# Residual graph convolution in three passes over a dense adjacency matrix

A Trainium2 kernel in raw Bass, and a series of changes to it. Each change is traced through the code, then its result is given.

In the first pass the sync engine streams adjacency tiles through a ring of four slots, the vector engine turns each into byte marks and packs the marks into bits, and the tensor engine forms neighbour sums. The second and third passes walk PIECES: the vector engine unpacks the bits into ring slots as 8-bit floats, and the tensor engine multiplies them by the high and low halves of the node features and raises slot_used once per piece. Each step also issues one project, whose z_done releases the vector work on an earlier chunk (add_bias, finish_second or finish_third). Partial sums made ahead of time, during the first pass, go to DRAM and return through part_slot for sums_in. All order between engines and DMAs comes from counted semaphores, and a flag selects a general path at the end.

## The inputs

The reference program's inputs, by name, type and shape:

~~~text
x: float32 [8192, 128]
adj: float32 [8192, 8192]
L0_gnn_W: float32 [128, 128]
L0_gnn_b: float32 [128]
L1_gnn_W: float32 [128, 128]
L1_gnn_b: float32 [128]
~~~

## The kernel

This version passes the check below. Parts that the changes do not touch are left out, as marked.

~~~python
import numpy as np
import concourse.bass as bass
from concourse import mybir
from contextlib import ExitStack
F32 = mybir.dt.float32
I32 = mybir.dt.int32
ALU = mybir.AluOpType
ACT = mybir.ActivationFunctionType
AX = mybir.AxisListType
F16 = mybir.dt.float16
E4 = mybir.dt.float8e4
E5 = mybir.dt.float8e5
U8 = mybir.dt.uint8
U32 = mybir.dt.uint32
U16 = mybir.dt.uint16
P = 128
N = 8192
D = 128
NB = N // P
CW = 512
CB = CW // P
NC = N // CW
TB = 4
TC = NB // TB
RING = 4
EPS = 1e-5
MAGIC = float(0x5F3759DF)
HUGE = 3e38
UB = 2 * TB
UC = NB // UB
WORDS = CW // 4
GB = 2
GC = UC // GB
GT = GB * UB // TB
MARK_RING = 8
TILE = TB * CW
MARK = 16.0
MARK_WORD = 0x10101010
MARK_BIT = 4
ONE_LOG = 5
ONE = 2.0 ** -ONE_LOG
LO = 64.0
H_SCALE = 4096.0
BIT = {0: 3, 4: 2, 2: 1, 6: 0, 1: 7, 5: 6, 3: 5, 7: 4}
NORM_PARTS = [16, 16, 32]
H_PART = 8
SUM_BOUND = 93000.0
KEPT = 3
KEPT_AFTER = (4, 5, 5, 6, 7, 7, 8, 9, 9, 10, 11, 11)
COUNT_STEPS = 11
SUMS_OUT_AFTER = 2
PROJECT_AFTER = 4
BIAS_AFTER = 7
SIGMOID_AFTER = 8
GATE_AFTER = 10
HIGH_AFTER = 11
LOW_AFTER = 14
COUNT_FROM = 2
KEPT_UNPACK_AFTER = 4
EARLY_OUT_LAG = 8
SECOND_ORDER = (3, 0, 4, 1, 5, 2, 6, 15, 7, 14, 8, 13, 9, 12, 10, 11)
THIRD_UNITS = ((0, 1), (2, 3), (6, 7), (4, 5))
PART_SLOTS = 8
def second_pieces(n):
    if n < KEPT:
        return [((UC - 1,), False)]
    first = n - 1
    units = list(range(first // 2, UC))
    return [(tuple(units[a:a + 2]), a == 0 and first % 2 == 1) for a in range(0, len(units), 2)]
class Piece:
    def __init__(self, step, n, units, half):
        self.step, self.n, self.units, self.half = step, n, units, half
    def blocks(self):
        for g, u in enumerate(self.units):
            for k in range(TB if self.half and g == 0 else 0, UB):
                yield u * UB + k, g, k
PIECES = [Piece(k, n, units, half) for k, n in enumerate(SECOND_ORDER) for units, half in second_pieces(n)]
PIECES += [Piece(NC + n, n, units, False) for n in range(NC) for units in THIRD_UNITS]
FIRST_PIECE = [min(m for m, piece in enumerate(PIECES) if piece.step == k) for k in range(2 * NC)] + [len(PIECES)]
PART_RANK = {n: r for r, n in enumerate(n for n in SECOND_ORDER if n >= KEPT)}
MADE_AT = {n: k for k, n in enumerate(SECOND_ORDER)}
def chain(dve, step, start):
    count = [start]
    def link(ins):
        ins.then_inc(step, 1)
        count[0] = count[0] + 1
        dve.wait_ge(step, count[0])
    return link
RSQRT_STEPS = 11
SCALE_STEPS = 5 + RSQRT_STEPS
# ... lines 91 to 103 left out
    link(nc.vector.scalar_tensor_tensor(var, tot[:, :, 1], 1.0 / D, tmp, ALU.mult, ALU.add))
    link(nc.vector.tensor_scalar(var, var, EPS, None, ALU.add))
    rsqrt(nc, link, var, rstd, tmp)
class GeneralSignals:
    def __init__(self, sem):
        self.x_in = [sem(f"g_x_in{q}") for q in range(4)]
        self.tile_in = [sem(f"g_tile_in{s}") for s in range(RING)]
        self.tile_mm, self.tile_red, self.degstep = sem("g_tile_mm"), sem("g_tile_red"), sem("g_degstep")
        self.degacc_done, self.own_ready = sem("g_degacc_done"), sem("g_own_ready")
        self.nT_ready, self.z_done, self.zb_ready = sem("g_nT_ready"), sem("g_z_done"), sem("g_zb_ready")
        self.sig_ready, self.node_ready, self.gated = sem("g_sig_ready"), sem("g_node_ready"), sem("g_gated")
        self.xch_in = [sem("g_xch_in0"), sem("g_xch_in1")]
        self.xn_ready = sem("g_xn_ready")
# ... lines 117 to 123 left out
def program(nc, x, adj, w0, b0, w1t, b1, out):
# ... lines 125 to 128 left out
    with ctx:
        def sb(name, shape, dt=F32):
            return ctx.enter_context(nc.sbuf_tensor(name, shape, dt))
        def pb(name):
            return ctx.enter_context(nc.psum_tensor(name, [P, CW], F32))
        def sem(name):
            return ctx.enter_context(nc.semaphore(name))
        xn_dram = nc.dram_tensor("xn_scratch", [N, D], F32, kind="Internal").ap()
        part_dram = nc.dram_tensor("part_scratch", [(NC - KEPT) * P, CW], F32, kind="Internal").ap()
# ... lines 138 to 189 left out
        G = GeneralSignals(sem)
# ... lines 191 to 218 left out
        kept_v = kept_marks[:, :].bitcast(U32).rearrange("p (n q w) -> p n q w", n=KEPT, q=CB)
        def blocks(buf, first, n):
            return buf[:, bass.ds(first * D, n * D)]
        def hi_of(node, j, n=1):
            return node[:, j * D:(j + n) * D]
        def lo_of(node, j, n=1):
            return node[:, (NB + j) * D:(NB + j + n) * D]
        def b3(ap):
            return ap.rearrange("p (j d) -> p j d", d=D)
        def bias(which):
            return b_sb[:, which * D:(which + 1) * D].unsqueeze(1).to_broadcast([P, CB, D])
        def half(buf, par):
            return buf[:, par * CW:(par + 1) * CW]
        def slot(i):
            return ring[:, (i % RING) * TILE:(i % RING + 1) * TILE]
        def mark_tile(g):
            return marks[:, (g % MARK_RING) * TILE:(g % MARK_RING + 1) * TILE]
        def part_slot(n):
            q = PART_RANK[n] % PART_SLOTS
            return parts_in[:, q * CW:(q + 1) * CW]
        def unpack_bit(dst, src, k):
            shift = ALU.logical_shift_left if BIT[k] < MARK_BIT else ALU.logical_shift_right
            return nc.vector.tensor_scalar(dst, src, abs(MARK_BIT - BIT[k]), MARK_WORD, shift, ALU.bitwise_and)
        def branch(eng, fast, general):
            eng.wait_ge(flag_ready, 1)
            found = eng.value_load(flag[0:1, 0:1], min_val=0, max_val=1)
            with eng.If(found == 0):
                fast()
            with eng.Else():
                for par in range(2):
                    eng.wait_ge(out_done[par], 16 * NC // 2)
                general()
        def chunks(eng, body):
            body(0, 0)
            with eng.Fori(1, NC // 2) as turn:
                body(turn, 1)
        block = ctx.enter_context(nc.Block())
        @block.sync
        def _(sp):
            def load_x(a, n, arrived):
                sp.dma_start(b3(node_b[:, a * D:(a + n) * D]), x_v[:, a:a + n, :]).then_inc(arrived, 16)
            def load_tile(g):
                sp.dma_start(slot(g), adj_t[g, :, :]).then_inc(tile_in[g % RING], 16)
            load_x(0, NORM_PARTS[0], x_in[0])
            load_tile(0)
            sp.dma_start(w_sb[:, 0:D], w0).then_inc(w_in, 16)
            sp.dma_start(w_sb[:, D:2 * D], w1t).then_inc(w_in, 16)
            sp.dma_start(b_sb[:, 0:D], b0.to_broadcast([P, D])).then_inc(w_in, 16)
            sp.dma_start(b_sb[:, D:2 * D], b1.to_broadcast([P, D])).then_inc(w_in, 16)
            load_x(NORM_PARTS[0], NORM_PARTS[1], x_in[1])
            load_tile(1)
            load_tile(2)
            load_x(NORM_PARTS[0] + NORM_PARTS[1], NORM_PARTS[2], x_in[2])
            load_tile(3)
            for g in range(RING, NC * TC):
                sp.wait_ge(marked, g - RING + 1)
                sp.wait_ge(counted, g - RING + 1)
                load_tile(g)
            sp.wait_ge(tile_mm, NC * TC)
            sp.wait_ge(bits_ready, NC * GC)
            for k, n in enumerate(SECOND_ORDER):
                par = k % 2
                if k >= 2:
                    sp.wait_ge(xn_ready, k - 1)
                sp.dma_start(b3(half(xch, par)), x_v[:, n * CB:(n + 1) * CB, :]).then_inc(xch_in[par], 16)
                if n >= KEPT:
                    sp.wait_ge(part_out, 16 * (n - KEPT + 1))
                    before = [k2 for k2, n2 in enumerate(SECOND_ORDER) if n2 >= KEPT and PART_RANK[n2] == PART_RANK[n] - PART_SLOTS]
                    if before:
                        sp.wait_ge(nT_ready, NC + before[0] + 1)
                    sp.dma_start(part_slot(n), part_v[n - KEPT, :, :]).then_inc(part_in[PART_RANK[n] % PART_SLOTS], 16)
            for n in range(NC):
                par = n % 2
                if n < 2:
                    sp.wait_ge(xn_ready, NC - 1 + n)
                    sp.wait_ge(xn_out[0], 16 * NC // 2)
                    sp.wait_ge(xn_out[1], 16 * NC // 2)
                else:
                    sp.wait_ge(out_ready, n - 1)
                sp.dma_start(b3(half(xch, par)), xn_v[:, n * CB:(n + 1) * CB, :]).then_inc(xch_in[par], 16)
            def general():
                for q in range(4):
                    load_x(q * 16, 16, G.x_in[q])
                for p in range(3):
                    def body(turn, least):
                        first = least == 0
                        for par in range(2):
                            c = turn * 2 + par
                            for i in range(TC):
                                g = c * TC + i + NC * TC * p
                                if not (p == 0 and first and par == 0 and i < RING):
                                    sp.wait_ge(G.tile_mm, g - RING + 1)
                                    if p == 0 or (p == 1 and first and par == 0 and i < RING):
                                        sp.wait_ge(G.tile_red, g - RING + 1)
                                sp.dma_start(slot(i), adj_t[bass.ds(c * TC + i, 1), :, :].rearrange("o p n -> p (o n)")
                                             ).then_inc(G.tile_in[i % RING], 16)
                    chunks(sp, body)
            branch(sp, lambda: sp.wait_ge(flag_ready, 1), general)
        @block.gpsimd
        def _(pool):
            nc.gpsimd.memset(ident[:, :], 0.0).then_inc(ident_zero, 1)
            pool.wait_ge(ident_zero, 1)
            nc.gpsimd.affine_select(out=ident[:, :], in_=ident[:, :], compare_op=ALU.not_equal, fill=1.0, base=0,
# ... lines 322 to 330 left out
            def general():
                def body(turn, least):
                    for par in range(2):
                        c = turn * 2 + par
                        if least == 0:
                            pool.wait_ge(G.node_ready, 2 * NC)
                        else:
                            pool.wait_ge(G.neigh_done, c - 1)
                        nc.gpsimd.tensor_copy(half(own, par), blocks(node_a, c * CB, CB)).then_inc(G.own_ready, 1)
                chunks(pool, body)
            branch(pool, lambda: pool.wait_ge(flag_ready, 1), general)
        @block.tensor
        def _(pe):
            def settle():
                pe.sem_inc(settled, 1)
            def project(t, w):
                pe.wait_ge(nT_ready, t + 1)
                if t > 2 * NC:
                    pe.wait_ge(out_ready, t - 2 * NC)
                elif t > 0:
                    pe.wait_ge(zb_ready, t)
                settle()
                for b in range(CB):
                    o = (t % 2) * CW + b * P
                    last = nc.tensor.matmul(z_ps[:, b * D:(b + 1) * D], nT[:, o:o + P], w, start=True, stop=True)
                last.then_inc(z_done, 1)
            def degree_columns(t):
                pe.wait_ge(counted16, t + 1)
                if t > 0:
                    pe.wait_ge(deg_done, t)
                for b in range(CB):
                    last = nc.tensor.matmul(deg_ps[:, b:b + 1], count16[:, b * P:(b + 1) * P], ones16[:, :], start=True, stop=True)
                last.then_inc(dcol_done, 1)
# ... lines 364 to 379 left out
            for c in range(NC):
# ... lines 381 to 383 left out
                for i in range(TC):
# ... lines 385 to 395 left out
                    if c >= 2 and i <= c - 2:
# ... lines 397 to 399 left out
                        if i == 0 and c > KEPT:
                            pe.wait_ge(early_ready, c - KEPT)
                            settle()
                        last = early(c, i, m)
                    last.then_inc(tile_mm, 1)
                    if c == 0 and i == 12:
                        pe.wait_ge(wsq_ready, 1)
                        nc.tensor.matmul(wsum_ps, ones[:, :], wsq, start=True, stop=True).then_inc(wsum_done, 1)
                    if c == 1 and i == 7:
                        pe.wait_ge(s_ready, 1)
                        nc.tensor.matmul(scol_ps, s_row[:, :], first_row[:, :], start=True, stop=True).then_inc(s_col_done, 1)
                    if c >= 1 and i == PROJECT_AFTER:
                        project(c - 1, w_sb[:, 0:D])
# ... lines 413 to 423 left out
            for m, piece in enumerate(PIECES):
# ... lines 425 to 430 left out
                if k == NC + 6 and first_of_step:
                    pe.wait_ge(differ_ready, 1)
                    nc.tensor.matmul(differ_ps, ones[:, :], flag_f[:, :], start=True, stop=True).then_inc(differ_sum, 1)
                pe.wait_ge(unpacked, m + 1)
                if first_of_step and k >= 2:
                    pe.wait_ge(nT_ready, NC + k - 1)
                settle()
                piece_blocks = list(piece.blocks())
                for at, (j, g, k8) in enumerate(piece_blocks):
                    if k == 0 and j % CB == 0 and j // CB >= NC - 2:
                        pe.wait_ge(node_ready, j // CB + 1)
                        settle()
                    if k == NC and j % CB == 0:
                        pe.wait_ge(node2_ready, MADE_AT[j // CB] + 1)
                        settle()
                    o = (g * UB + k8) * CW
                    byte = slot(m).bitcast(U8)[:, o:o + CW]
                    opens = first_of_step and at == 0 and not (second and n < KEPT)
                    closes = last_of_step and at == len(piece_blocks) - 1
                    nc.tensor.matmul(into[:, :], hi_of(node, j), byte.bitcast(E4), start=opens, stop=False)
                    last = nc.tensor.matmul(into[:, :], lo_of(node, j), byte.bitcast(low), start=False, stop=closes)
                    if first_of_step and at == 6:
                        project(NC + k - 1, w_sb[:, 0:D] if k <= NC else w_sb[:, D:2 * D])
                        if k == 0:
                            degree_columns(NC - 2)
                    if m == 2 and at == 6:
                        degree_columns(NC - 1)
                last.then_inc(slot_used, 1)
            project(3 * NC - 1, w_sb[:, D:2 * D])
            def general():
                def g_project(t, par, p, first):
                    pe.wait_ge(G.nT_ready, t + 1)
                    if not (first and p == 0):
                        pe.wait_ge(G.zb_ready, t)
                    w = w_sb[:, 0:D] if p < 2 else w_sb[:, D:2 * D]
                    for b in range(CB):
                        last = nc.tensor.matmul(z_ps[:, b * D:(b + 1) * D], nT[:, par * CW + b * P:par * CW + (b + 1) * P], w,
                                                start=True, stop=True)
                    last.then_inc(G.z_done, 1)
                    if p == 0:
                        pe.wait_ge(G.degacc_done, t + 1)
                        if not first:
                            pe.wait_ge(G.deg_done, t)
                        for b in range(CB):
                            last = nc.tensor.matmul(deg_ps[:, b:b + 1], degacc[:, par * CW + b * P:par * CW + (b + 1) * P],
                                                    ones[:, 0:1], start=True, stop=True)
                        last.then_inc(G.dcol_done, 1)
                for p in range(3):
                    h = node_b if p == 1 else node_a
                    def body(turn, least):
                        first = least == 0
                        for par in range(2):
                            c = turn * 2 + par
                            t = c + NC * p
                            for i in range(TC):
                                pe.wait_ge(G.tile_in[i % RING], 16 * (t * (TC // RING) + i // RING + 1))
                                if p == 0 and first and par == 0 and i % 4 == 0:
                                    pe.wait_ge(G.h_ready, i // 4 + 1)
                                if p > 0 and first and par == 0:
                                    pe.wait_ge(G.node_ready, NC * (p - 1) + i + 1)
                                for q in range(TB):
                                    j = i * TB + q
                                    last = nc.tensor.matmul(acc_ps[par][:, :], h[:, j * D:(j + 1) * D], slot(i)[:, q * CW:(q + 1) * CW],
                                                            start=(j == 0), stop=(j == NB - 1 and p < 2))
                                last.then_inc(G.tile_mm, 1)
                                if i == 1 and not (first and par == 0 and p == 0):
                                    g_project(t - 1, 1 - par, p - 1 if first and par == 0 else p, first and p == 0 and par == 1)
                            if p == 2:
                                pe.wait_ge(G.own_ready, c + 1)
                                for b in range(CB):
                                    o = par * CW + b * D
                                    last = nc.tensor.matmul(acc_ps[par][:, b * P:(b + 1) * P], own[:, o:o + D], ident[:, :],
                                                            start=False, stop=(b == CB - 1))
                                last.then_inc(G.neigh_done, 1)
                    chunks(pe, body)
                g_project(3 * NC - 1, 1, 2, False)
            branch(pe, lambda: pe.wait_ge(flag_ready, 1), general)
        @block.scalar
        def _(act):
            def make_h(part):
                first = part * H_PART
                act.wait_ge(ln_ready, 1 + [sum(NORM_PARTS[:q + 1]) > first for q in range(len(NORM_PARTS))].index(True))
                for j in range(first, first + H_PART):
                    last = nc.scalar.activation(blocks(node_b, j, 1), blocks(node_b, j, 1), ACT.Relu,
                                                bias=nmr[:, j:j + 1], scale=rstd[:, j:j + 1])
                last.then_inc(hy_ready, 1)
            def sums_out(t):
                act.wait_ge(tile_mm, (t + 1) * TC)
                if t >= 2:
                    act.wait_ge(z_done, t - 1)
                nc.scalar.mul(half(nT, t % 2), acc_ps[t % 2][:, :], 1 / (ONE * H_SCALE)).then_inc(nT_ready, 1)
            def early_out(c):
                act.wait_ge(tile_mm, c * TC + c - 1)
                if c == KEPT:
                    act.wait_ge(alpha_ready, 1)
                else:
                    act.wait_ge(part_out, 16 * (c - KEPT))
                nc.scalar.activation(stage[:, :], early_ps[:, :], ACT.Identity, scale=alpha[:, 0:1]).then_inc(early_ready, 1)
                act.wait_ge(early_ready, c - KEPT + 1)
                act.dma_start(part_v[c - KEPT, :, :], stage[:, :]).then_inc(part_out, 16)
            def sigmoid(t):
                act.wait_ge(zb_ready, t + 1)
                nc.scalar.activation(sig[:, :], zb[:, :], ACT.Sigmoid).then_inc(sig_ready, 1)
            def high_part(c):
                act.wait_ge(yn_ready, c + 1)
                nc.scalar.mul(hi_of(node_b16, c * CB, CB), y[:, :], -1 / LO).then_inc(hi_ready, 1)
# ... lines 537 to 592 left out
            def general():
                for q in range(4):
                    act.wait_ge(G.ln_ready, q + 1)
                    for j in range(q * 16, q * 16 + 16):
                        last = nc.scalar.activation(blocks(node_a, j, 1), blocks(node_b, j, 1), ACT.Relu,
                                                    bias=nmr[:, j:j + 1], scale=rstd[:, j:j + 1])
                    last.then_inc(G.h_ready, 1)
                for p in range(3):
                    def body(turn, least):
                        first = least == 0
                        for par in range(2):
                            c = turn * 2 + par
                            t = c + NC * p
                            if p == 1 and not first:
                                act.wait_ge(G.xn_ready, c - 1)
                            if p == 2 and first:
                                act.wait_ge(G.xn_ready, NC - 1 + par)
                            if p == 2 and not first:
                                act.wait_ge(G.xb_ready, c - 1)
                            if p == 2 and first and par == 0:
                                act.wait_ge(G.xn_out[0], 16 * NC // 2)
                                act.wait_ge(G.xn_out[1], 16 * NC // 2)
                            if p > 0:
                                src = x_v if p == 1 else xn_v
                                act.dma_start(b3(half(xch, par)), src[:, bass.ds(c * CB, CB), :]).then_inc(G.xch_in[par], 16)
                            if p == 2:
                                act.wait_ge(G.neigh_done, c + 1)
                            else:
                                act.wait_ge(G.tile_mm, TC * (t + 1))
                            nc.scalar.copy(half(nT, par), acc_ps[par][:, :]).then_inc(G.nT_ready, 1)
                            if p < 2:
                                act.wait_ge(G.zb_ready, t + 1)
                                nc.scalar.activation(sig[:, :], zb[:, :], ACT.Sigmoid).then_inc(G.sig_ready, 1)
                            if p == 1:
                                act.wait_ge(G.stats_ready, c + 1)
                                for b in range(CB):
                                    o = par * CW + b * D
                                    last = nc.scalar.activation(blocks(node_a, c * CB + b, 1), xnew[:, o:o + D],
                                                                ACT.Relu, bias=nmr[:, b:b + 1], scale=rstd[:, b:b + 1])
                                last.then_inc(G.node_ready, 1)
                                act.wait_ge(G.xn_ready, c + 1)
                                act.dma_start(xn_v[:, bass.ds(c * CB, CB), :], b3(half(xnew, par))).then_inc(G.xn_out[par], 16)
                            if p == 2:
                                act.wait_ge(G.out_ready, c + 1)
                                act.dma_start(out_v[:, bass.ds(c * CB, CB), :], b3(half(xnew, par))).then_inc(G.out_done[par], 16)
                    chunks(act, body)
                for par in range(2):
                    act.wait_ge(G.out_done[par], 16 * NC // 2)
            branch(act, fast, general)
        @block.vector
        def _(dve):
# ... lines 644 to 656 left out
            def first_norm(part):
                norm((ln_stat, ln_step, ln_ready), x_in[part], part, sum(NORM_PARTS[:part]), NORM_PARTS[part], H_SCALE)
            def h_low(part):
                dve.wait_ge(hhi_ready, part + 1)
                nc.vector.tensor_tensor(lo_of(node_a16, part * H_PART, H_PART), blocks(node_b, part * H_PART, H_PART),
                                        hi_of(node_a16, part * H_PART, H_PART), ALU.subtract).then_inc(h_ready, 1)
            def mark(g):
                dve.wait_ge(tile_in[g % RING], 16 * (g // RING + 1))
                if g >= MARK_RING:
                    dve.wait_ge(tile_mm, g - MARK_RING + 1)
                nc.vector.tensor_scalar(mark_tile(g), slot(g), 1.0, MARK, ALU.is_equal, ALU.mult).then_inc(marked, 1)
            def pack_half(r):
                first = (r * GT % MARK_RING) * TILE
                m = marks[:, first:first + GT * TILE].bitcast(U32).rearrange("p (g h w) -> p g h w", g=GB, h=2)
                dve.wait_ge(marked, (r + 1) * GT)
                nc.vector.scalar_tensor_tensor(pack4.rearrange("p (g w) -> p g w", g=GB), m[:, :, 0, :], 1, m[:, :, 1, :],
                                               ALU.logical_shift_left, ALU.bitwise_or).then_inc(pack4_ready, 1)
            def pack_again(r):
                dve.wait_ge(pack4_ready, r + 1)
                p4 = pack4.rearrange("p (g h w) -> p g h w", g=GB, h=2)
                nc.vector.scalar_tensor_tensor(pack2.rearrange("p (g w) -> p g w", g=GB), p4[:, :, 0, :], 2, p4[:, :, 1, :],
                                               ALU.logical_shift_left, ALU.bitwise_or).then_inc(pack2_ready, 1)
            def pack_last(r):
                dve.wait_ge(pack2_ready, r + 1)
                p2 = pack2.rearrange("p (g h w) -> p g h w", g=GB, h=2)
                nc.vector.scalar_tensor_tensor(bits_v[:, r // GC, r % GC * GB:(r % GC + 1) * GB, :], p2[:, :, 0, :], 4, p2[:, :, 1, :],
                                               ALU.logical_shift_right, ALU.bitwise_or).then_inc(bits_ready, 1)
            def count_one(c, step):
                link = chain(dve, count_step, COUNT_STEPS * c + step)
                src = bits[:, c * UC * WORDS:(c + 1) * UC * WORDS]
                a, b, n4, n2, n1 = count_a, count_b, 4 * WORDS, 2 * WORDS, WORDS
                def fields(to, of, shift, mask):
                    if shift:
                        link(nc.vector.tensor_scalar(to, of, shift, mask, ALU.logical_shift_right, ALU.bitwise_and))
                    else:
                        link(nc.vector.tensor_scalar(to, of, mask, None, ALU.bitwise_and))
                def plus(to, of, z, op=ALU.add):
                    link(nc.vector.tensor_tensor(to.bitcast(U16), of.bitcast(U16), z.bitcast(U16), op))
                if step == 0:
# ... lines 696 to 722 left out
            def degrees(c):
                dve.wait_ge(dcol_done, c + 1)
                nc.vector.tensor_scalar(deg[:, c * CB:(c + 1) * CB], deg_ps, 1.0, None, ALU.add).then_inc(deg_done, 1)
# ... lines 726 to 733 left out
            def add_bias(t):
                dve.wait_ge(z_done, t + 1)
                if t > 0:
                    dve.wait_ge(sig_ready, t)
                nc.vector.tensor_tensor(b3(zb[:, :]), b3(z_ps[:, :]), bias(0), ALU.add).then_inc(zb_ready, 1)
# ... lines 739 to 742 left out
            def gate(c):
                dve.wait_ge(zs_ready, c + 1)
                dve.wait_ge(sig_ready, c + 1)
                nc.vector.scalar_tensor_tensor(y[:, :], y[:, :], -LO, sig[:, :], ALU.mult, ALU.mult).then_inc(yn_ready, 1)
            def low_part(c):
                dve.wait_ge(hi_ready, c + 1)
                nc.vector.scalar_tensor_tensor(lo_of(node_b16, c * CB, CB), hi_of(node_b16, c * CB, CB), -LO, y[:, :],
                                               ALU.mult, ALU.subtract).then_inc(node_ready, 1)
            def feature_scales():
                link = chain(dve, bound_step, 0)
                dve.wait_ge(wsum_done, 1)
                link(nc.vector.tensor_scalar(wsq, wsum_ps, 1e-30, None, ALU.add))
                rsqrt(nc, link, wsq, bound, wtmp)
                link(nc.vector.tensor_tensor(bound, bound, wsq, ALU.mult))
                link(nc.vector.scalar_tensor_tensor(wtmp, b_sb[:, 0:D], -1.0, b_sb[:, 0:D], ALU.mult, ALU.max))
                link(nc.vector.scalar_tensor_tensor(bound, bound, SUM_BOUND, wtmp, ALU.mult, ALU.add))
                link(nc.vector.tensor_scalar(bound, bound, 1e-18, None, ALU.max))
                link(nc.vector.tensor_scalar(bound.bitcast(I32), bound.bitcast(I32), 0x7F800000, None, ALU.bitwise_and))
                nc.vector.tensor_scalar(s_row[:, :].bitcast(I32), bound.bitcast(I32), -1.0, float((127 + 127 + 14) << 23),
                                        ALU.mult, ALU.add).then_inc(s_ready, 1)
                dve.wait_ge(s_ready, 1)
            def scale_back():
# ... lines 765 to 767 left out
                nc.vector.tensor_scalar(alpha[:, :].bitcast(I32), alpha[:, :].bitcast(I32), -1.0,
                                        float((127 + 127 + ONE_LOG) << 23), ALU.mult, ALU.add).then_inc(alpha_ready, 1)
            nc.vector.memset(ones[:, :], 1.0).then_inc(ones_set, 1)
            nc.vector.memset(ones16[:, :], 1.0).then_inc(ones_set, 1)
# ... lines 772 to 775 left out
            for c in range(NC):
                for i in range(TC):
# ... lines 778 to 789 left out
                        pack_half(r)
                    if c == 0 and i == 9:
                        dve.wait_ge(w_in, 64)
                        nc.vector.tensor_tensor(wsq, w_sb[:, 0:D], w_sb[:, 0:D], ALU.mult).then_inc(wsq_ready, 1)
                    if c == 0 and i == 10:
                        dve.wait_ge(ident_set, 1)
                        nc.vector.tensor_scalar(ident8[:, :], ident[:, :], ONE, None, ALU.mult, saturate=False).then_inc(ident8_set, 1)
                    if c == 1 and i == 3:
                        feature_scales()
                    if c == 1 and i == 9:
                        scale_back()
                    if c >= 2 and i == KEPT_UNPACK_AFTER:
                        kept_unpack(c)
# ... lines 803 to 814 left out
                    if c >= 1 and i == COUNT_FROM + COUNT_STEPS:
                        count_columns(c - 1)
            def unpack(m):
                piece = PIECES[m]
                if m >= RING:
                    dve.wait_ge(slot_used, m - RING + 1)
                to = slot(m).bitcast(U32).rearrange("p (g k w) -> p g k w", g=GB, k=UB)
                a, n = piece.units[0], len(piece.units)
                for k in range(UB):
                    skip = 1 if piece.half and k < TB else 0
                    if skip < n:
                        last = unpack_bit(to[:, skip:n, k, :], bits_v[:, piece.n, a + skip:a + n, :], k)
                if piece.step >= NC and piece.n // 2 in piece.units:
                    own_node(m, piece, last)
                else:
                    last.then_inc(unpacked, 1)
            def own_node(m, piece, last):
                last.then_inc(own_unpacked, 1)
                dve.wait_ge(own_unpacked, piece.n + 1)
                first = (piece.units.index(piece.n // 2) * UB + piece.n % 2 * CB) * CW
                to = slot(m).bitcast(E4)
                three = to[:, first:first + 3 * (CW + P)].rearrange("p (q w) -> p q w", q=3)[:, :, 0:P]
                fourth = to[:, first + 3 * (CW + P):first + 3 * (CW + P) + P]
                nc.vector.tensor_tensor(three, three, ident8[:, :].unsqueeze(1).to_broadcast([P, 3, P]), ALU.add, saturate=False)
                nc.vector.tensor_tensor(fourth, fourth, ident8[:, :], ALU.add, saturate=False).then_inc(unpacked, 1)
            def sums_in(k):
                n, par = SECOND_ORDER[k], k % 2
                dve.wait_ge(slot_used, FIRST_PIECE[k + 1])
                if n < KEPT:
                    nc.vector.tensor_scalar(half(nT, par), kept_ps[n][:, :], alpha[:, 0:1], None, ALU.mult).then_inc(nT_ready, 1)
                else:
                    dve.wait_ge(part_in[PART_RANK[n] % PART_SLOTS], 16 * (PART_RANK[n] // PART_SLOTS + 1))
                    nc.vector.scalar_tensor_tensor(half(nT, par), acc_ps[par][:, :], alpha[:, 0:1], part_slot(n),
                                                   ALU.mult, ALU.add).then_inc(nT_ready, 1)
            def finish_second(k):
                n, par, t = SECOND_ORDER[k], k % 2, NC + k
                xn = half(xnew, par)
                add_bias(t)
                dve.wait_ge(sig_ready, t + 1)
                nc.vector.tensor_tensor(zb[:, :], zb[:, :], sig[:, :], ALU.mult).then_inc(gated, 1)
                dve.wait_ge(gated, k + 1)
                dve.wait_ge(xch_in[par], 16 * (k // 2 + 1))
                if k >= 2:
                    dve.wait_ge(xn_out[par], 16 * (k // 2))
                nc.vector.tensor_tensor(xn, half(xch, par), zb[:, :], ALU.add).then_inc(xn_ready, 1)
                dve.wait_ge(xn_ready, k + 1)
                for b in range(CB):
                    last = nc.vector.bn_stats(stats[:, b * 6:b * 6 + 6], xn[:, b * D:(b + 1) * D])
                last.then_inc(stat_done, 1)
                dve.wait_ge(stat_done, k + 1)
                if k > 0:
                    dve.wait_ge(y2_ready, k)
                norm_scales(nc, chain(dve, scale_step, k * SCALE_STEPS), stats[:, 0:6 * CB], mv[:, 0:2 * CB],
                            var[:, 0:CB], rstd[:, 0:CB], tmp[:, 0:CB])
                nc.vector.scalar_tensor_tensor(rstd[:, 0:CB], rstd[:, 0:CB], H_SCALE, dinv[:, n * CB:(n + 1) * CB],
                                               ALU.mult, ALU.mult).then_inc(rs_done, 1)
                dve.wait_ge(rs_done, k + 1)
                twice_mean = mv[:, 0:2 * CB].rearrange("p (j s) -> p j s", s=2)[:, :, 0]
                nc.vector.scalar_tensor_tensor(nmr[:, 0:CB], twice_mean, -0.5, rstd[:, 0:CB], ALU.mult, ALU.mult).then_inc(stats_ready, 1)
            def prepare_out(n):
                par = n % 2
                dve.wait_ge(xch_in[par], 16 * (NC // 2 + n // 2 + 1))
                nc.vector.tensor_tensor(b3(half(xch, par)), b3(half(xch, par)), bias(1), ALU.add).then_inc(xb_ready, 1)
            def finish_third(n):
                par = n % 2
                dve.wait_ge(z_done, 2 * NC + n + 1)
                dve.wait_ge(xb_ready, n + 1)
                if n < 2:
                    dve.wait_ge(xn_out[par], 16 * NC // 2)
                    dve.wait_ge(y2_ready, NC)
                else:
                    dve.wait_ge(out_done[par], 16 * (n // 2))
                for b in range(CB):
                    o = par * CW + b * D
                    last = nc.vector.scalar_tensor_tensor(xnew[:, o:o + D], z_ps[:, b * D:(b + 1) * D],
                                                          dinv[:, n * CB + b:n * CB + b + 1], xch[:, o:o + D], ALU.mult, ALU.add)
                last.then_inc(out_ready, 1)
            def compare_counts():
# ... lines 893 to 896 left out
                link(nc.vector.tensor_tensor(differ[:, :], nz_chunk[:, :], one_count[:, :], ALU.not_equal))
                nc.vector.tensor_reduce(flag_f[:, :], differ[:, :], AX.X, ALU.max).then_inc(differ_ready, 1)
            last = NC * GC - 1
            pack_again(last)
# ... lines 901 to 908 left out
            scale_z(NC - 1)
            degrees(NC - 2)
            count_columns(NC - 1)
            gate(NC - 1)
            unpack(RING - 1)
            low_part(NC - 1)
            made = RING
            for k in range(2 * NC):
                if k == 0:
                    degrees(NC - 1)
                    dve.wait_ge(deg_done, NC)
                    rsqrt(nc, chain(dve, dinv_step, 0), deg[:, :], dinv[:, :], tmp[:, :])
                elif k <= NC:
                    finish_second(k - 1)
                else:
                    finish_third(k - 1 - NC)
                while made < min(len(PIECES), FIRST_PIECE[k + 1] + RING - 1):
                    if made == FIRST_PIECE[NC]:
                        dve.wait_ge(ident8_set, 1)
                    unpack(made)
                    made += 1
                if k < NC:
                    sums_in(k)
                else:
                    prepare_out(k - NC)
                if k == NC + 3:
                    compare_counts()
                if k == NC + 8:
                    dve.wait_ge(differ_sum, 1)
                    nc.vector.tensor_scalar(flag[:, :], differ_ps, 0.0, None, ALU.is_gt).then_inc(flag_ready, 1)
            finish_third(NC - 1)
            def general():
                for q in range(4):
                    norm((G.ln_stat, G.ln_step, G.ln_ready), G.x_in[q], q, q * 16, 16, 1.0)
                for p in range(3):
                    def body(turn, least):
                        first = least == 0
                        for par in range(2):
                            c = turn * 2 + par
                            t = c + NC * p
                            if p == 0:
                                acc = half(degacc, par)
                                for i in range(TC):
                                    g = c * TC + i
                                    dve.wait_ge(G.tile_in[i % RING], 16 * (c * (TC // RING) + i // RING + 1))
                                    if i == 0 and not first:
                                        dve.wait_ge(G.dcol_done, c - 1)
                                    til = slot(i).rearrange("p (q n) -> p n q", q=TB)
                                    nc.vector.tensor_reduce(acc if i == 0 else degtile, til, AX.X, ALU.add).then_inc(G.tile_red, 1)
                                    dve.wait_ge(G.tile_red, g + 1)
                                    if i > 0:
                                        last = nc.vector.tensor_tensor(acc, acc, degtile, ALU.add)
                                        last.then_inc(G.degacc_done if i == TC - 1 else G.degstep, 1)
                                        if i < TC - 1:
                                            dve.wait_ge(G.degstep, c * (TC - 2) + i)
                                dve.wait_ge(G.z_done, c + 1)
                                nc.vector.tensor_tensor(b3(zb[:, :]), b3(z_ps[:, :]), bias(0), ALU.add).then_inc(G.zb_ready, 1)
                                dve.wait_ge(G.dcol_done, c + 1)
                                nc.vector.tensor_scalar(deg[:, bass.ds(c * CB, CB)], deg_ps, 1.0, None, ALU.add).then_inc(G.deg_done, 1)
                                dve.wait_ge(G.sig_ready, c + 1)
                                nc.vector.tensor_tensor(blocks(node_b, c * CB, CB), zb[:, :], sig[:, :], ALU.mult).then_inc(G.node_ready, 1)
                                continue
                            zb3, z3, x_c, xn = b3(zb[:, :]), b3(z_ps[:, :]), half(xch, par), half(xnew, par)
                            dve.wait_ge(G.z_done, t + 1)
                            if p == 1:
                                nc.vector.tensor_tensor(zb3, z3, bias(0), ALU.add).then_inc(G.zb_ready, 1)
                                dve.wait_ge(G.sig_ready, t + 1)
                                nc.vector.tensor_tensor(zb[:, :], zb[:, :], sig[:, :], ALU.mult).then_inc(G.gated, 1)
                                dve.wait_ge(G.gated, c + 1)
                                dve.wait_ge(G.xch_in[par], 16 * turn + 16)
                                if not first:
                                    dve.wait_ge(G.xn_out[par], 16 * turn)
                                nc.vector.tensor_tensor(xn, x_c, zb[:, :], ALU.add).then_inc(G.xn_ready, 1)
                                dve.wait_ge(G.xn_ready, c + 1)
                                for b in range(CB):
# ... lines 984 to 1020 left out
def kernel(x, adj, L0_gnn_W, L0_gnn_b, L1_gnn_W, L1_gnn_b):
# ... lines 1022 to 1033 left out
    args = [nc.dram_tensor(k, a.shape, mybir.dt.from_np(a.dtype), kind="ExternalInput").ap() for k, a in arrays.items()]
    out = nc.dram_tensor("out", (N, D), F32, kind="ExternalOutput").ap()
# ... lines 1036 to 1039 left out
~~~

## The check

Each version is built for the chip and then run in the instruction-level simulator with its race detector on. The run must end, and the outputs must be finite and agree with the reference within bounds. A version can fail by a data race (a PSUM bank conflict among them), a semaphore race, a deadlock, NaN or inf, wrong values, a read of memory that it has not written, or a refusal by the build. The simulator fills memory that was never written with NaN and refuses most reads of bytes that still belong to an earlier tile.

## Change 1, to the kernel above

~~~diff
--- before.py
+++ after.py
@@ -835,8 +835,8 @@
                 to = slot(m).bitcast(E4)
                 three = to[:, first:first + 3 * (CW + P)].rearrange("p (q w) -> p q w", q=3)[:, :, 0:P]
                 fourth = to[:, first + 3 * (CW + P):first + 3 * (CW + P) + P]
-                nc.vector.tensor_tensor(three, three, ident8[:, :].unsqueeze(1).to_broadcast([P, 3, P]), ALU.add, saturate=False)
-                nc.vector.tensor_tensor(fourth, fourth, ident8[:, :], ALU.add, saturate=False).then_inc(unpacked, 1)
+                nc.vector.tensor_tensor(three, three, ident8[:, :].unsqueeze(1).to_broadcast([P, 3, P]), ALU.add, saturate=True)
+                nc.vector.tensor_tensor(fourth, fourth, ident8[:, :], ALU.add, saturate=True).then_inc(unpacked, 1)
             def sums_in(k):
                 n, par = SECOND_ORDER[k], k % 2
                 dve.wait_ge(slot_used, FIRST_PIECE[k + 1])
~~~

The two additions of ident8 into the unpacked bytes in own_node now convert their results to the 8-bit float with saturation on. Two things are to be checked: whether every sum written to three and fourth lies in the range where both settings give the same byte, and whether those bytes still mean the intended values when the matmuls read them as E4 and as low.

`unpack_bit` ends in a bitwise_and with `MARK_WORD`, so every byte in `three` and `fourth` is 0x00 or 0x10 before the addition. The kernel takes 0x10 as `ONE`, 2 to the -5: in E4 that byte has exponent field 2 and mantissa 0. `ident8` holds 0 or `ONE`. The possible sums are therefore 0, 2^-5 and 2^-4, whose bytes are 0x00, 0x10 and 0x18. The largest has exponent field 3 of a 4-bit field, each is exactly representable, and none is infinite or NaN. Saturation acts on results beyond the top of the format, so both settings write the same byte in every position.

The matmuls read these bytes through `byte.bitcast(E4)` and `byte.bitcast(low)`. Both are views that convert nothing, so the meaning depends only on the stored byte. In E4 the diagonal gains exactly 2^-5, the weight of one edge. The `low` view receives the byte that saturate=False would have stored, so its product is the same number too. `unpacked` still fires on the second addition.

Verdict: it passes the check.

Result: the version passed the check.

## Change 2, to the kernel above

~~~diff
--- before.py
+++ after.py
@@ -793,7 +793,7 @@
                         nc.vector.tensor_tensor(wsq, w_sb[:, 0:D], w_sb[:, 0:D], ALU.mult).then_inc(wsq_ready, 1)
                     if c == 0 and i == 10:
                         dve.wait_ge(ident_set, 1)
-                        nc.vector.tensor_scalar(ident8[:, :], ident[:, :], ONE, None, ALU.mult, saturate=False).then_inc(ident8_set, 1)
+                        nc.vector.tensor_scalar(ident8[:, :], ident[:, :], ONE, None, ALU.mult, saturate=True).then_inc(ident8_set, 1)
                     if c == 1 and i == 3:
                         feature_scales()
                     if c == 1 and i == 9:
~~~

The scaling of ident by ONE into the 8-bit ident8 now converts with saturation on. Two things are to be checked: whether the zeros and the ONE entries written to ident8 have the same bytes under either setting, and whether the additions in own_node, which keep saturate=False, still yield the intended diagonal values from ident8.

`ident` is cleared by `memset(ident[:, :], 0.0)` and given `fill=1.0` by the affine_select, so it contains zeros and ones, and `dve.wait_ge(ident_set, 1)` stands before it is read. Multiplying by `ONE` leaves 0 or 2^-5. In E4 these are the bytes 0x00 and 0x10, the second with exponent field 2 and mantissa 0. Both are exact and far below the top exponent field of 15. Saturation alters only results beyond the format's range, so `ident8` gets the same bytes with it on or off.

In `own_node` the other addend comes from `unpack_bit`, whose bitwise_and with `MARK_WORD` leaves 0x00 or 0x10, that is 0 or 2^-5. Off the diagonal of each 128-column block the byte is unchanged, since `ident8` is 0 there. On the diagonal the sum is 2^-5 or 2^-4, bytes 0x10 and 0x18, exact and in range, so saturate=False has nothing to overflow. The wait on `ident8_set` at `FIRST_PIECE[NC]` puts the scaling before the first addition. Every diagonal entry gains exactly `ONE`.

Verdict: it passes the check.

Result: the version passed the check.

## Change 3, to the kernel above

~~~diff
--- before.py
+++ after.py
@@ -57,7 +57,7 @@
 LOW_AFTER = 14
 COUNT_FROM = 2
 KEPT_UNPACK_AFTER = 4
-EARLY_OUT_LAG = 8
+EARLY_OUT_LAG = 2
 SECOND_ORDER = (3, 0, 4, 1, 5, 2, 6, 15, 7, 14, 8, 13, 9, 12, 10, 11)
 THIRD_UNITS = ((0, 1), (2, 3), (6, 7), (4, 5))
 PART_SLOTS = 8
@@ -78,6 +78,14 @@
 PIECES += [Piece(NC + n, n, units, False) for n in range(NC) for units in THIRD_UNITS]
 FIRST_PIECE = [min(m for m, piece in enumerate(PIECES) if piece.step == k) for k in range(2 * NC)] + [len(PIECES)]
 PART_RANK = {n: r for r, n in enumerate(n for n in SECOND_ORDER if n >= KEPT)}
+def project_blocks():
+    sizes = [sum(len(list(piece.blocks())) for piece in PIECES if piece.step == k) for k in range(2 * NC)]
+    at = [6]
+    for k in range(1, 2 * NC):
+        at.append(min(max(6, PROJECT_GAP - (sizes[k - 1] - at[k - 1])), sizes[k] - 2))
+    return at
+PROJECT_GAP = 28
+PROJECT_BLOCK = project_blocks()
 MADE_AT = {n: k for k, n in enumerate(SECOND_ORDER)}
 def chain(dve, step, start):
     count = [start]
@@ -436,6 +444,8 @@
                     pe.wait_ge(nT_ready, NC + k - 1)
                 settle()
                 piece_blocks = list(piece.blocks())
+                if first_of_step:
+                    of_step = 0
                 for at, (j, g, k8) in enumerate(piece_blocks):
                     if k == 0 and j % CB == 0 and j // CB >= NC - 2:
                         pe.wait_ge(node_ready, j // CB + 1)
@@ -449,7 +459,7 @@
                     closes = last_of_step and at == len(piece_blocks) - 1
                     nc.tensor.matmul(into[:, :], hi_of(node, j), byte.bitcast(E4), start=opens, stop=False)
                     last = nc.tensor.matmul(into[:, :], lo_of(node, j), byte.bitcast(low), start=False, stop=closes)
-                    if first_of_step and at == 6:
+                    if of_step == PROJECT_BLOCK[k]:
                         project(NC + k - 1, w_sb[:, 0:D] if k <= NC else w_sb[:, D:2 * D])
                         if k == 0:
                             degree_columns(NC - 2)
~~~

The projection of each step is now issued where of_step equals PROJECT_BLOCK[k], and EARLY_OUT_LAG drops from 8 to 2. Two things are to be checked: whether of_step equals PROJECT_BLOCK[k] at exactly one block of every step, so that each z_done arrives, and whether early_out at the shorter lag awaits only tile_mm counts that the tensor engine can reach by then.

`of_step` is set to 0 at a step's first piece, and the diff adds no statement that advances it. Every entry of `PROJECT_BLOCK` is at least 6, since the smallest step has 8 blocks and min(6, 8 - 2) is 6. The comparison is thus false at every block. The chunk loop issues project(0) to project(14), so `z_done` stops at 15. For chunk 15 `add_bias` waits for `z_done` 16, which project(15) in step 0 would bring. `zb_ready` therefore never reaches 16, sigmoid(15) on the scalar engine stays parked, and gate(NC - 1) would lack `sig_ready` 16.

The tensor engine gets no further than degree_columns(NC - 1) in piece 2: it waits for `counted16` 16 from count_columns(NC - 1), which stands behind `scale_z(NC - 1)` on the stopped vector queue. The final project lies after all pieces. The circle is closed. degree_columns(NC - 2) is lost by the same condition, but its consumer comes later. early_out(c) awaits `tile_mm` c * TC + c - 1, at most 254, all counts of the chunk loop and none of step 0.

Verdict: it deadlocks.

Result: the version deadlocked.

~~~text
DeadlockException: Deadlock detected!
simulate(): machine quiescent with 20 timeline(s) still parked — deadlock:
  core 0 I-11766: parked on SemWait { wait: SyncWait { sync_type: semaphore, id: 178, ant_name: Some("zb_ready"), wait_mode: sem_ge_imm, wait_value: Some(16), wait_reg: None }, receive_overhead_ns: 8 }
  core 0 I-11768: parked on DeviceAcquire { device: Engine { engine: Activation, component: WAIT_STAGE }, role: OTHER, parts: DeviceParts { mask: 65535, mode: 0 } }
  core 0 I-11770: parked on DeviceAcquire { device: Engine { engine: Activation, component: WAIT_STAGE }, role: OTHER, parts: DeviceParts { mask: 65535, mode: 0 } }
  core 0 I-11772: parked on DeviceAcquire { device: Engine { engine: Activation, component: WAIT_STAGE }, role: OTHER, parts: DeviceParts { mask: 65535, mode: 0 } }
[cut]
~~~

## Change 4, to the kernel above

~~~diff
--- before.py
+++ after.py
@@ -32,7 +32,7 @@
 GB = 2
 GC = UC // GB
 GT = GB * UB // TB
-MARK_RING = 8
+MARK_RING = 4
 TILE = TB * CW
 MARK = 16.0
 MARK_WORD = 0x10101010
@@ -57,10 +57,10 @@
 LOW_AFTER = 14
 COUNT_FROM = 2
 KEPT_UNPACK_AFTER = 4
-EARLY_OUT_LAG = 8
+EARLY_OUT_LAG = 2
 SECOND_ORDER = (3, 0, 4, 1, 5, 2, 6, 15, 7, 14, 8, 13, 9, 12, 10, 11)
 THIRD_UNITS = ((0, 1), (2, 3), (6, 7), (4, 5))
-PART_SLOTS = 8
+PART_SLOTS = 4
 def second_pieces(n):
     if n < KEPT:
         return [((UC - 1,), False)]
~~~

MARK_RING and PART_SLOTS are each halved to 4, and EARLY_OUT_LAG drops from 8 to 2. Two things are to be checked: whether pack_half has finished reading its GT mark tiles before mark writes those tiles again, and whether each load into part_slot waits for the sums_in that read the slot's previous contents, without a circular wait.

With `MARK_RING` at 4, `first` in pack_half is r * 4 % 4 = 0 for every r, and GT * TILE spans the whole ring: pack_half(0) reads mark tiles 0 to 3. mark(4) writes `mark_tile(4)`, which is tile 0 again. Its waits are `tile_in[0]` at 32 and, since g >= MARK_RING, `tile_mm` at 1. The first orders the adjacency load, the second the tensor engine's use of tile 0. Neither says that pack_half(0) has finished; its signal is `pack4_ready`, which `pack_again` awaits. Both instructions are on the vector engine, but the Trainium skill's VectorE page calls the drain between two of them a start-to-start gap and no fence. The write to `marks` is unordered against the earlier read, a data race at the first reuse of the ring.

For `part_slot`, the load of rank r waits for the `nT_ready` of rank r - 4. Rank 4, chunk 15 at k = 7, waits for 17, raised by sums_in(0); rank 12, k = 15, waits for 28 from sums_in(11). Each such sums_in is at least four steps back, so this place has neither overwrite nor circle.

Verdict: it fails with a data race.

Result: the version failed with a data race.

~~~text
RaceCondition: Single-core race (core 0)
WRITE(marks) without proper synchronization with prior op READ(marks) which is DVE instruction #129, but this WRITE is only synchronized with DVE instructions through #127.
Prior Instruction I-12789 : DVE TensorScalarPtr wait:S[marked]>=4 out=[dt.uint32@xnew_set:[[1024, 128], [1, 1024]]] in=[dt.uint32@marks_set:[[2048, 128], [1024, 2], [1, 512]], 1, dt.uint32@marks_set+512:[[2048, 128], [1024, 2], [1, 512]]] op0=AluOpType.logical_shift_left reverse0=False op1=AluOpType.bitwise_or reverse1=False apply_transpose=False is_tensor_scalar_addr=False is_scalar_tensor_tensor=True is_tensor_tensor_scan=False negate_second_output=False  update:S[pack4_ready]++1
[cut]
~~~

## Change 5, to the kernel above

~~~diff
--- before.py
+++ after.py
@@ -57,7 +57,7 @@
 LOW_AFTER = 14
 COUNT_FROM = 2
 KEPT_UNPACK_AFTER = 4
-EARLY_OUT_LAG = 8
+EARLY_OUT_LAG = 2
 SECOND_ORDER = (3, 0, 4, 1, 5, 2, 6, 15, 7, 14, 8, 13, 9, 12, 10, 11)
 THIRD_UNITS = ((0, 1), (2, 3), (6, 7), (4, 5))
 PART_SLOTS = 8
@@ -78,6 +78,14 @@
 PIECES += [Piece(NC + n, n, units, False) for n in range(NC) for units in THIRD_UNITS]
 FIRST_PIECE = [min(m for m, piece in enumerate(PIECES) if piece.step == k) for k in range(2 * NC)] + [len(PIECES)]
 PART_RANK = {n: r for r, n in enumerate(n for n in SECOND_ORDER if n >= KEPT)}
+def project_blocks():
+    sizes = [sum(len(list(piece.blocks())) for piece in PIECES if piece.step == k) for k in range(2 * NC)]
+    at = [6]
+    for k in range(1, 2 * NC):
+        at.append(min(max(6, PROJECT_GAP - (sizes[k - 1] - at[k - 1])), sizes[k] - 2))
+    return at
+PROJECT_GAP = 28
+PROJECT_BLOCK = project_blocks()
 MADE_AT = {n: k for k, n in enumerate(SECOND_ORDER)}
 def chain(dve, step, start):
     count = [start]
@@ -436,6 +444,8 @@
                     pe.wait_ge(nT_ready, NC + k - 1)
                 settle()
                 piece_blocks = list(piece.blocks())
+                if first_of_step:
+                    of_step = 0
                 for at, (j, g, k8) in enumerate(piece_blocks):
                     if k == 0 and j % CB == 0 and j // CB >= NC - 2:
                         pe.wait_ge(node_ready, j // CB + 1)
@@ -449,12 +459,13 @@
                     closes = last_of_step and at == len(piece_blocks) - 1
                     nc.tensor.matmul(into[:, :], hi_of(node, j), byte.bitcast(E4), start=opens, stop=False)
                     last = nc.tensor.matmul(into[:, :], lo_of(node, j), byte.bitcast(low), start=False, stop=closes)
-                    if first_of_step and at == 6:
+                    if of_step == PROJECT_BLOCK[k]:
                         project(NC + k - 1, w_sb[:, 0:D] if k <= NC else w_sb[:, D:2 * D])
                         if k == 0:
                             degree_columns(NC - 2)
                     if m == 2 and at == 6:
                         degree_columns(NC - 1)
+                    of_step += 1
                 last.then_inc(slot_used, 1)
             project(3 * NC - 1, w_sb[:, D:2 * D])
             def general():
~~~

Each step's projection is now issued at the block PROJECT_BLOCK[k], counted across pieces by of_step, and EARLY_OUT_LAG drops from 8 to 2. Two things are to be checked: whether the pieces up to PROJECT_BLOCK[k] are unpacked before add_bias or finish_third waits on that projection's z_done, and whether of_step meets PROJECT_BLOCK[k] exactly once in every step.

The recurrence gives `PROJECT_BLOCK` values from 6 to 26: 6, 6, 26, 6, 26 at the start, 26 at k = 16 and 6 afterwards. First pieces hold 8, 12 or 16 blocks, so block 26 lies in a step's second piece. When the vector engine enters iteration k, the loop of iteration k - 1 has carried `made` to at least FIRST_PIECE[k] + 3, so three pieces from FIRST_PIECE[k] on are unpacked before add_bias or finish_third waits for `z_done` NC + k. The projection's `nT_ready` NC + k comes from sums_in(k - 1) for k from 1 to NC, also in iteration k - 1. At k = 16, blocks 0 to 26 cover chunks 0 to 6, whose largest `node2_ready` demand is MADE_AT[6] + 1 = 7, far short of the sixteenth chunk still pending.

`of_step` is 0 at the first block of a step and grows by one per block across its pieces. Each entry is at most sizes[k] - 2, so equality occurs at exactly one block and each step raises `z_done` once. `early_out(c)` carries its own waits, on tile c - 2 of chunk c and on `part_out`.

Verdict: it passes the check.

Result: the version passed the check.
